# Expert phase: TensorE instruction stream regrouped to issue work for two tiles at a time with longer lags

A Trainium2 kernel in raw Bass, reviewed for correctness before it was run.

## The reference

~~~python
import numpy as np
import jax
import jax.numpy as jnp
def _softmax(x, axis=-1):
    return jax.nn.softmax(x, axis=axis)
def _gelu(x):
    return jax.nn.gelu(x, approximate=True)
def _silu(x):
    return jax.nn.silu(x)
def _sigmoid(x):
    return jax.nn.sigmoid(x)
def _layernorm(x, axis=-1, eps=1e-05):
    m = jnp.mean(x, axis=axis, keepdims=True)
    v = jnp.var(x, axis=axis, keepdims=True)
    return (x - m) / jnp.sqrt(v + eps)
def _scatter_add(tgt, idx, src, axis=0):
    return tgt.at[idx].add(src)
def _segment_sum(src, seg, n):
    return jax.ops.segment_sum(src, seg, n)
kernel_name = 'mk_adaln_d1_jaxref_r8_56bee1'
def setup_inputs(seed: int=0):
    np.random.seed(seed)
    _w = jnp.asarray
    def _L0_attn_setup():
        import jax, jax.numpy as jnp
        import numpy as np
        EPS = 1e-05
        H = 16
        def rms(x, w=None):
            y = x * jax.lax.rsqrt(jnp.mean(jnp.square(x), axis=-1, keepdims=True) + EPS)
            return y * w if w is not None else y
        def rotate_every_two(x):
            x1 = x[..., ::2]
            x2 = x[..., 1::2]
            return jnp.stack([-x2, x1], axis=-1).reshape(x.shape)
        def theta_shift(x, sin, cos):
            return x * cos + rotate_every_two(x) * sin
        def retnet_rel_pos(S, Dh):
            angle = 1.0 / 10000.0 ** jnp.linspace(0.0, 1.0, Dh // 2)
            angle = jnp.repeat(angle, 2)
            idx = jnp.arange(S, dtype=jnp.float32)
            sin = jnp.sin(idx[:, None] * angle[None, :])
            cos = jnp.cos(idx[:, None] * angle[None, :])
            decay = jnp.log(1.0 - 2.0 ** (-5.0 - jnp.arange(H, dtype=jnp.float32)))
            i = jnp.arange(S)[:, None]
            j = jnp.arange(S)[None, :]
            expnt = jnp.where(i >= j, (i - j).astype(jnp.float32)[None, :, :] * decay[:, None, None], -jnp.inf)
            mask = jnp.exp(expnt)
            mask = jnp.nan_to_num(mask)
            mask = mask / jnp.sqrt(jnp.sum(mask, axis=-1, keepdims=True))
            return (sin, cos, mask)
        key = jax.random.key(seed)
        B, S, E, F = (4, 128, 256, 1024)
        ks = jax.random.split(key, 12)
        sE = 1.0 / np.sqrt(E)
        sF = 1.0 / np.sqrt(F)
        return {'x': jax.random.normal(ks[0], (B, S, E), jnp.float32), 'q_w': jax.random.normal(ks[1], (E, E), jnp.float32) * sE, 'k_w': jax.random.normal(ks[2], (E, E), jnp.float32) * sE, 'v_w': jax.random.normal(ks[3], (E, E), jnp.float32) * sE, 'g_w': jax.random.normal(ks[4], (E, E), jnp.float32) * sE, 'out_w': jax.random.normal(ks[5], (E, E), jnp.float32) * sE, 'fc1_w': jax.random.normal(ks[6], (E, F), jnp.float32) * sE, 'fc1_b': jnp.zeros((F,), jnp.float32), 'fc2_w': jax.random.normal(ks[7], (F, E), jnp.float32) * sF, 'fc2_b': jnp.zeros((E,), jnp.float32), 'retn_norm_w': jnp.ones((E,), jnp.float32), 'final_norm_w': jnp.ones((E,), jnp.float32)}
    _L0_attn_in = _L0_attn_setup()
    def _L0_ffn_setup():
        import jax, jax.numpy as jnp
        import numpy as np
        B, S, H = (4, 128, 256)
        E, K, I, SI = (16, 4, 176, 704)
        def _silu_mul(gu, inter):
            return jax.nn.silu(gu[:, :inter]) * gu[:, inter:]
        key = jax.random.key(seed)
        ks = jax.random.split(key, 7)
        s = 0.02
        return {'hidden_states': jax.random.normal(ks[0], (B, S, H), jnp.float32), 'gate_w': jax.random.normal(ks[1], (E, H), jnp.float32) * s, 'expert_gate_up': jax.random.normal(ks[2], (E, 2 * I, H), jnp.float32) * s, 'expert_down': jax.random.normal(ks[3], (E, H, I), jnp.float32) * s, 'shared_gate_up': jax.random.normal(ks[4], (2 * SI, H), jnp.float32) * s, 'shared_down': jax.random.normal(ks[5], (H, SI), jnp.float32) * s, 'shared_gate_vec': jax.random.normal(ks[6], (1, H), jnp.float32) * s}
    _L0_ffn_in = _L0_ffn_setup()
    _L0_c = _w((lambda *s: np.random.randn(*s).astype(np.float32) * 0.05)(1, 256))
    _L0_wmod = _w((lambda *s: np.random.randn(*s).astype(np.float32) * 0.05)(256, 6 * 256) * 256 ** (-0.5))
    _d = {'L0_attn_x': _L0_attn_in['x'], 'L0_attn_q_w': _L0_attn_in['q_w'], 'L0_attn_k_w': _L0_attn_in['k_w'], 'L0_attn_v_w': _L0_attn_in['v_w'], 'L0_attn_g_w': _L0_attn_in['g_w'], 'L0_attn_out_w': _L0_attn_in['out_w'], 'L0_attn_fc1_w': _L0_attn_in['fc1_w'], 'L0_attn_fc1_b': _L0_attn_in['fc1_b'], 'L0_attn_fc2_w': _L0_attn_in['fc2_w'], 'L0_attn_fc2_b': _L0_attn_in['fc2_b'], 'L0_attn_retn_norm_w': _L0_attn_in['retn_norm_w'], 'L0_attn_final_norm_w': _L0_attn_in['final_norm_w'], 'L0_ffn_gate_w': _L0_ffn_in['gate_w'], 'L0_ffn_expert_gate_up': _L0_ffn_in['expert_gate_up'], 'L0_ffn_expert_down': _L0_ffn_in['expert_down'], 'L0_ffn_shared_gate_up': _L0_ffn_in['shared_gate_up'], 'L0_ffn_shared_down': _L0_ffn_in['shared_down'], 'L0_ffn_shared_gate_vec': _L0_ffn_in['shared_gate_vec'], 'L0_c': _L0_c, 'L0_wmod': _L0_wmod}
    _x0 = _d['L0_attn_x']
    _d['L0_attn_x'] = jax.random.normal(jax.random.fold_in(jax.random.key(seed), 1), (1, 2048, 256), dtype=_x0.dtype)
    del _x0
    return _d
def reference(L0_attn_x, L0_attn_q_w, L0_attn_k_w, L0_attn_v_w, L0_attn_g_w, L0_attn_out_w, L0_attn_fc1_w, L0_attn_fc1_b, L0_attn_fc2_w, L0_attn_fc2_b, L0_attn_retn_norm_w, L0_attn_final_norm_w, L0_ffn_gate_w, L0_ffn_expert_gate_up, L0_ffn_expert_down, L0_ffn_shared_gate_up, L0_ffn_shared_down, L0_ffn_shared_gate_vec, L0_c, L0_wmod):
    def _L0_attn_ref(x, q_w, k_w, v_w, g_w, out_w, fc1_w, fc1_b, fc2_w, fc2_b, retn_norm_w, final_norm_w):
        import jax, jax.numpy as jnp
        import numpy as np
        EPS = 1e-05
        H = 16
        def rms(x, w=None):
            y = x * jax.lax.rsqrt(jnp.mean(jnp.square(x), axis=-1, keepdims=True) + EPS)
            return y * w if w is not None else y
        def rotate_every_two(x):
            x1 = x[..., ::2]
            x2 = x[..., 1::2]
            return jnp.stack([-x2, x1], axis=-1).reshape(x.shape)
        def theta_shift(x, sin, cos):
            return x * cos + rotate_every_two(x) * sin
        def retnet_rel_pos(S, Dh):
            angle = 1.0 / 10000.0 ** jnp.linspace(0.0, 1.0, Dh // 2)
            angle = jnp.repeat(angle, 2)
            idx = jnp.arange(S, dtype=jnp.float32)
            sin = jnp.sin(idx[:, None] * angle[None, :])
            cos = jnp.cos(idx[:, None] * angle[None, :])
            decay = jnp.log(1.0 - 2.0 ** (-5.0 - jnp.arange(H, dtype=jnp.float32)))
            i = jnp.arange(S)[:, None]
            j = jnp.arange(S)[None, :]
            expnt = jnp.where(i >= j, (i - j).astype(jnp.float32)[None, :, :] * decay[:, None, None], -jnp.inf)
            mask = jnp.exp(expnt)
            mask = jnp.nan_to_num(mask)
            mask = mask / jnp.sqrt(jnp.sum(mask, axis=-1, keepdims=True))
            return (sin, cos, mask)
        B, S, E = x.shape
        Dh = E // H
        scaling = Dh ** (-0.5)
        sin, cos, mask = retnet_rel_pos(S, Dh)
        residual = x
        h = rms(x, retn_norm_w)
        q = h @ q_w
        k = h @ k_w * scaling
        v = h @ v_w
        g = h @ g_w
        def split_heads(t):
            return t.reshape(B, S, H, Dh).transpose(0, 2, 1, 3)
        q, k, v_h = (split_heads(q), split_heads(k), split_heads(v))
        qr = theta_shift(q, sin, cos)
        kr = theta_shift(k, sin, cos)
        qk = jnp.einsum('bhsd,bhtd->bhst', qr, kr) * mask
        denom = jnp.clip(jnp.abs(jax.lax.stop_gradient(jnp.sum(qk, axis=-1, keepdims=True))), 1.0, None)
        qk = qk / denom
        o = jnp.einsum('bhst,bhtd->bhsd', qk, v_h)
        o = o.transpose(0, 2, 1, 3)
        o = rms(o)
        o = o.reshape(B, S, E)
        o = jax.nn.silu(g) * o
        o = o @ out_w
        x = residual + o
        residual = x
        h = rms(x, final_norm_w)
        h = jax.nn.gelu(h @ fc1_w + fc1_b)
        h = h @ fc2_w + fc2_b
        return residual + h
    def _L0_ffn_ref(hidden_states, gate_w, expert_gate_up, expert_down, shared_gate_up, shared_down, shared_gate_vec):
        import jax, jax.numpy as jnp
        import numpy as np
        B, S, H = (4, 128, 256)
        E, K, I, SI = (16, 4, 176, 704)
        def _silu_mul(gu, inter):
            return jax.nn.silu(gu[:, :inter]) * gu[:, inter:]
        orig_shape = hidden_states.shape
        x = hidden_states.reshape(-1, H)
        router_logits = x @ gate_w.T
        routing_probs = jax.nn.softmax(router_logits.astype(jnp.float32), axis=-1)
        topk_w, topk_idx = jax.lax.top_k(routing_probs, K)
        topk_w = topk_w / topk_w.sum(axis=-1, keepdims=True)
        topk_w = topk_w.astype(x.dtype)
        combine = (jax.nn.one_hot(topk_idx, E, dtype=x.dtype) * topk_w[..., None]).sum(1)
        shared = _silu_mul(x @ shared_gate_up.T, SI) @ shared_down.T
        shared = shared * jax.nn.sigmoid(x @ shared_gate_vec.T)
        def step(acc, ew):
            w_gu, w_d, cw = ew
            h = _silu_mul(x @ w_gu.T, I)
            return (acc + h @ w_d.T * cw[:, None], None)
        acc0 = jnp.zeros_like(x)
        sparse, _ = jax.lax.scan(step, acc0, (expert_gate_up, expert_down, combine.T))
        return (shared + sparse).reshape(orig_shape)
    x = L0_attn_x
    mod = (_silu(L0_c) @ L0_wmod).reshape(L0_c.shape[0], 6, 1, -1)
    sa, ca, ga, sb, cb, gb = (mod[:, 0], mod[:, 1], mod[:, 2], mod[:, 3], mod[:, 4], mod[:, 5])
    ga = (2 * (ga >= 0) - 1) * jnp.maximum(jnp.abs(ga), 0.25)
    gb = (2 * (gb >= 0) - 1) * jnp.maximum(jnp.abs(gb), 0.25)
    h = _layernorm(x, axis=-1) * (1 + ca) + sa
    x = x + ga * _L0_attn_ref(h, L0_attn_q_w, L0_attn_k_w, L0_attn_v_w, L0_attn_g_w, L0_attn_out_w, L0_attn_fc1_w, L0_attn_fc1_b, L0_attn_fc2_w, L0_attn_fc2_b, L0_attn_retn_norm_w, L0_attn_final_norm_w)
    h = _layernorm(x, axis=-1) * (1 + cb) + sb
    x = x + gb * _L0_ffn_ref(h, L0_ffn_gate_w, L0_ffn_expert_gate_up, L0_ffn_expert_down, L0_ffn_shared_gate_up, L0_ffn_shared_down, L0_ffn_shared_gate_vec)
    return x
_drawn_inputs = setup_inputs
def setup_inputs(seed=0):
    import zlib
    import numpy as np
    out = dict(_drawn_inputs(seed))
    spreads = {'L0_attn_fc1_b': (0.0, 0.507),
     'L0_attn_fc2_b': (0.0, 0.317),
     'L0_attn_retn_norm_w': (1.0, 0.2),
     'L0_attn_final_norm_w': (1.0, 0.537)}
    factors = {'L0_ffn_gate_w': 8.0,
     'L0_ffn_expert_gate_up': 8.0,
     'L0_ffn_expert_down': 8.0,
     'L0_ffn_shared_gate_up': 8.0,
     'L0_ffn_shared_down': 8.0,
     'L0_ffn_shared_gate_vec': 8.0}
    for name, (base, spread) in spreads.items():
        noise = np.random.default_rng([zlib.crc32(name.encode()), seed]).standard_normal(out[name].shape)
        drawn = base * np.exp(spread * noise) if base else spread * noise
        out[name] = jnp.asarray(drawn.astype(out[name].dtype))
    for name, factor in factors.items():
        out[name] = (out[name] * factor).astype(out[name].dtype)
    return out
~~~

## The kernel before

This version passed the check below.

Parts that the change does not touch are left out, as marked.

~~~python
from contextlib import ExitStack
import numpy as np
import concourse.bass as bass
from concourse import mybir
F32 = mybir.dt.float32
F32R = mybir.dt.float32r
ALU = mybir.AluOpType
ACT = mybir.ActivationFunctionType
AX = mybir.AxisListType
P = 128
N = 2048
E = 256
KB = E // P
NT = N // P
H = 16
DH = E // H
PAIRS = H // 2
STRIP = 32
F = 1024
FB = F // P
NX = 16
NR = NX + 1
TOPK = 4
I = 176
IT = I - P
GU = 2 * I
SI = 704
SBLOCKS = [(0, 128), (128, 128), (256, 128), (384, 128), (512, 96), (608, 96)]
ETILES = N * TOPK // P + NX
ROW = E + 4
SPARE = N * TOPK
G = 512
NG = N // G
TPG = G // P
EPS = 1e-5
TINY = float(np.finfo(np.float32).tiny)
def shape_tables():
# ... lines 38 to 54 left out
    state_decay = np.broadcast_to(chunk[None, :, None], (P, H, DH + 1))
    return {
        "t_cos": tiled(cos), "t_sin": tiled(sin), "t_norm": tiled(norm),
        "t_decay": decay.astype(f32).reshape(P, H * P), "t_qdecay": q_decay.astype(f32), "t_vdecay": v_decay.astype(f32),
# ... lines 59 to 67 left out
def per(count, t):
    return t * count + count
def upto(t):
    return min(t + 1, NT) if isinstance(t, int) else t + 1
def build(nc, io, out):
    ctx = ExitStack()
    dram = {n: nc.dram_tensor(n, shape, F32, kind="Internal").ap() for n, shape in (
        ("dispatched", (ETILES * P, ROW)), ("results", (N * TOPK + 4 * P, E)), ("x3_rows", (N, E)), ("x4_rows", (N, E)))}
    with ctx:
        scopes = [ctx]
        def sb(name, shape, dt=F32, side="left"):
            return scopes[-1].enter_context(nc.sbuf_tensor(name, shape, dt, side=side))
        phase_sems = []
        def sem(name):
            phase_sems.append(nc.alloc_semaphore(name))
            return phase_sems[-1]
        def release_sems():
            nc.clear_and_free_semaphores(phase_sems)
# ... lines 86 to 89 left out
        def wait(eng, s, value):
            if isinstance(value, int) and value <= 0:
                return
            eng.wait_ge(s, value)
        bank = [ctx.enter_context(nc.psum_tensor(f"bank{b}", [P, 512], F32)) for b in range(8)]
# ... lines 95 to 99 left out
        s_filled = nc.alloc_semaphore("filled")
        s_down = nc.alloc_semaphore("down_in")
# ... lines 102 to 136 left out
def setup_and_attention(nc, io, scopes, sb, sem, wait, alone, bank, ident, neghalf, eps, modb, gb, h_all, x2T, wf1, wf2):
    with ExitStack() as local:
# ... lines 139 to 169 left out
        HI, LO = (q_parts[:, :, 0:2, :], k_parts[:, :, 0::2, :]), (q_parts[:, :, 2:4, :], k_parts[:, :, 1::2, :])
        def twice(heads):
            return heads.unsqueeze(2).broadcast_to([P, H, 2, DH])
        qs = sb("qs", [P, E])
        vpad = sb("vpad", [P, 2, H, STRIP])
# ... lines 175 to 193 left out
        S = {n: sem("s_" + n) for n in names}
        block = local.enter_context(nc.Block())
        x_tiles = io["L0_attn_x"].rearrange("a (t p) e -> (a t) p e", p=P)
        LAGS = 3
# ... lines 198 to 226 left out
        TABLES = [(ident, "t_ident"), (cos, "t_cos"), (sin, "t_sin"), (norm, "t_norm"), (qdecay, "t_qdecay"),
                  (vdecay, "t_vdecay"), (smask, "t_smask"), (sdecay, "t_sdecay")]
        ALL_TABLES, PREP = 16 * len(TABLES), 6
        QKVG = [(k, cols, scale) for k in range(KB) for cols, scale in ((slice(0, E), rw), (slice(E, 2 * E), rwk), (slice(2 * E, 4 * E), rw))]
        @block.scalar
        def _(act):
# ... lines 233 to 308 left out
            def body(t, p, live):
                q = 1 - p
                if isinstance(t, int):
                    high_weights(t)
                if live(1): value_gate(t - 1, q)
# ... lines 314 to 325 left out
        def _(pool):
# ... lines 327 to 392 left out
            def body(t, p, live):
                q = 1 - p
                if isinstance(t, int) and t == 5:
                    pool.wait_ge(S["w1_lo"], KB)
                if live(0): rstd_x(t, p)
# ... lines 398 to 409 left out
        def _(dve):
# ... lines 411 to 539 left out
            def body(t, p, live):
                q = 1 - p
                if isinstance(t, int):
                    low_weights(t)
                if live(0): stats(t, p)
# ... lines 545 to 560 left out
        def _(pe):
# ... lines 562 to 572 left out
            def product3(dst, lhs, rhs, start, stop):
                nc.tensor.matmul(dst, lhs[0], rhs[0], start=start, stop=False)
                nc.tensor.matmul(dst, lhs[0], rhs[1], start=False, stop=False)
                return nc.tensor.matmul(dst, lhs[1], rhs[0], start=False, stop=stop)
            def transpose_h(t, p):
                pe.wait_ge(S["hr"], per(1, t))
# ... lines 579 to 669 left out
            def body(t, p, live):
                q = 1 - p
                if isinstance(t, int) and t == LAGS:
                    pe.wait_ge(S["wo_lo"], 1)
                if live(2): state_update(t - 2, p)
# ... lines 675 to 687 left out
def mlp(nc, io, scopes, sb, sem, wait, alone, bank, ident, neghalf, eps, modb, h_all, x2T, wf1, wf2, h3T,
        rows, logits, order, chosen, before_tile, ebefore, wsg, dram, s_filled):
    with ExitStack() as local:
# ... lines 691 to 695 left out
        RING = 4
# ... lines 697 to 709 left out
        S = {n: sem("m_" + n) for n in names}
# ... lines 711 to 715 left out
        SKEW = 2
        TAIL = FB - TPG
        SCH = 2 * SI // GU
        def chunk(n):
            cols = slice(n * GU, n * GU + GU)
            return stage[:, n % 2, :, :], [w[:, :, cols] for w in wsg]
        def groups(eng, body):
            body(0, True)
# ... lines 724 to 727 left out
        def _(sp):
# ... lines 729 to 745 left out
            FILLS = ETILES // 4 // NG
# ... lines 747 to 851 left out
        def _(dve):
# ... lines 853 to 914 left out
            def body(g, first):
                for b in range(FB):
# ... lines 917 to 932 left out
                    if not first and b == FB - 1:
                        choose(g - 1, 0)
                    if b == 0 and not (isinstance(g, int) and g < 2):
                        keep_logits(g - 2, TPG - 1)
                        compare(g - 2, 1)
                    if b == 1 and not (isinstance(g, int) and g < 2):
                        choose(g - 2, 1)
            groups(nc.vector, body)
# ... lines 941 to 953 left out
        def _(pe):
# ... lines 955 to 991 left out
            def body(g, first):
                for b in range(FB):
# ... lines 994 to 996 left out
                    elif not first:
                        second_product(g - 1, FB - SKEW + b)
                    if b == 0 and not (isinstance(g, int) and g < 2):
                        route(g - 2, TPG - 1)
                    if not first and b > TAIL:
# ... lines 1002 to 1012 left out
def shared_and_dispatch(nc, io, scopes, sb, sem, wait, alone, bank, gb, weights, tile_expert, h3T, rows, logits,
                        order, chosen, before_tile, ebefore, wsg, wgu, dram, s_filled, s_down):
    INT = mybir.dt.int32
    NB = len(SBLOCKS)
    RING, SKEW = 3, 2
    with ExitStack() as local:
# ... lines 1019 to 1038 left out
        S = {n: sem("r_" + n) for n in names}
# ... lines 1040 to 1043 left out
        NCHUNKS = 3
# ... lines 1045 to 1052 left out
        def chunk(n):
            b = 2 * n
            start, m = SBLOCKS[b]
            return (io["shared_d"][start:start + 2 * m, :].rearrange("(b p) n -> p b n", p=m),
                    stage[0:m, n % 2, :, 0:E], [w[0:m, b:b + 2, :] for w in wsd])
        def arrived(n, p):
            return ((n - p) * 8 + 16)
        def expert_chunk(e, p):
            return stage[:, p, :, :], [w[:, :, e, :] for w in wgu]
        @block.sync
        def _(sp):
# ... lines 1064 to 1069 left out
            experts_gu = io["expert_gu"].rearrange("(k p) e n -> e p k n", p=P)
            def load_expert(e, i):
                wait(sp, S["w_lo"], NCHUNKS + e - 1)
                p = (NCHUNKS + i) % 2
# ... lines 1074 to 1080 left out
            def body(g, q):
                first = isinstance(g, int) and g == 0
                for i in range(TPG):
                    if not first and i == 2:
                        for n in range(TPG):
                            store_x4(g - 1, n)
                    load_expert(g * TPG + i, i)
                for i in range(TPG):
                    load_x3(g, i)
# ... lines 1090 to 1117 left out
        def _(act):
# ... lines 1119 to 1138 left out
            def body(g, q):
                for b in range(NB):
                    hidden(g, b)
                    if isinstance(g, int) and g == 0 and b == 1:
                        high_down(2)
                    if isinstance(g, int) and g == 0 and b == NB - 1:
                        exponentials()
                    if 1 <= b <= TPG:
# ... lines 1147 to 1151 left out
        def _(dve):
# ... lines 1153 to 1160 left out
            def flat(x):
                return x[:, :, :].rearrange("p t e -> p (t e)")
            def choose(t):
                chain(nc.vector.tensor_tensor(versus[:, :, :], logits[:, t, 0:NX].unsqueeze(1).broadcast_to([P, NX, NX]),
# ... lines 1165 to 1250 left out
            def body(g, q):
                for b in range(NB):
                    if b == SKEW and not (isinstance(g, int) and g == 0):
                        for i in range(TPG):
                            add_shared(g - 1, i, 1 - q)
                    if isinstance(g, int) and g == 0 and b == 0:
                        choose(NT - 3)
                    hidden(g, b)
                    if isinstance(g, int):
                        route(g, b)
                    if 1 <= b <= TPG:
# ... lines 1262 to 1267 left out
        def _(pe):
# ... lines 1269 to 1281 left out
                    for k in range(KB):
                        for i, (wn, xn_) in enumerate(((0, 0), (0, 1), (1, 0))):
                            mm = nc.tensor.matmul(dst[b % 2][0:m, :], wsg[wn][:, k, part + start:part + start + m], h3T[xn_][:, k, cols],
                                                  start=(k == 0 and i == 0), stop=(k == KB - 1 and i == 2))
                    mm.then_inc(S[done], 1)
            def second_product(g, b, q):
                n, m = g * NB + b, SBLOCKS[b][1]
                if isinstance(g, int) and g == 0:
                    pe.wait_ge(S["w_lo"], b // 2 + 1)
                pe.wait_ge(S["a_lo"], n + 1)
                if b == 0:
                    wait(pe, S["sh"], (g - 1) * TPG)
                    if isinstance(g, int) and g == 1:
                        pe.wait_ge(S["slots"], 1)
                for i in range(TPG):
                    dst = outs[q][i // 2][:, (i % 2) * E:(i % 2) * E + E]
                    for j, (an, wn) in enumerate(((0, 0), (0, 1), (1, 0))):
                        mm = nc.tensor.matmul(dst, a1[an][0:m, b % RING, i * P:i * P + P], wsd[wn][0:m, b, :],
                                              start=(b == 0 and j == 0 and i % 2 == 0), stop=(b == NB - 1 and j == 2), skip_group_check=True)
                mm.then_inc(S["fc2"], 1)
            def body(g, q):
                for b in range(NB):
                    first_product(g, b)
                    if isinstance(g, int) and g == 0 and b == 2:
                        count()
                    if b >= SKEW:
                        second_product(g, b - SKEW, q)
                    elif not (isinstance(g, int) and g == 0):
                        second_product(g - 1, NB - SKEW + b, 1 - q)
            groups(nc.tensor, body)
            for b in range(NB - SKEW, NB):
                second_product(NG - 1, b, (NG - 1) % 2)
        scopes.pop()
def experts(nc, io, scopes, sb, sem, wait, alone, bank, ident, gb, tile_expert, wgu, rows, dram, s_down):
    INT = mybir.dt.int32
    XR, YR = 8, 4
    with ExitStack() as local:
        scopes.append(local)
        wda = [sb(f"wda_{n}", [P, NX, E], F32R) for n in ("hi", "lo")]
        wdb = [sb(f"wdb_{n}", [IT, NX, E], F32R) for n in ("hi", "lo")]
        stage = sb("d_stage", [P, 2, 4, E])
        xe = sb("xe", [P, XR, ROW])
        xT = [sb(f"xT_{n}", [P, 2, KB, P], F32R) for n in ("hi", "lo")]
        sg = sb("e_sg", [P, 2, I])
        hx = sb("hx", [P, 2, 2 * P])
        hT = [sb(f"e_hT_{n}", [P, 4, 2 * P], F32R) for n in ("hi", "lo")]
        yb = sb("yb", [P, YR, E])
        names = "x4_in st_in0 st_in1 w_hi w_lo zero xT_ps x_hi x_lo gu_ps sg hx hT_ps h_hi h_lo y_ps y".split()
        S = {n: sem("e_" + n) for n in names}
        s_in = [sem(f"e_in{r}") for r in range(XR)]
        s_sent = [sem(f"e_sent{r}") for r in range(YR)]
        t_bank, gu_bank, hT_bank, y_bank = bank[0:2], bank[2:4], bank[4:6], bank[6:8]
        dispatched = dram["dispatched"].rearrange("(j p) c -> j p c", p=P)
        NCH = 8
        LAG = 4
        def chunk(n):
            e = 4 * (n % 4)
            if n < 4:
                return rows[:, e:e + 4, 0:E], [x[:, e:e + 4, :] for x in wda]
            return stage[0:IT, n % 2, :, :], [x[:, e:e + 4, :] for x in wdb]
        def sent(j, r):
            return (j - r % YR) * (16 // YR) + 16
        def pipeline(eng, body):
            for t in range(XR):
                body(t, t % XR, lambda lag, t=t: t - lag >= 0)
            with eng.Fori(1, ETILES // XR) as j:
                for r in range(XR):
                    body(j * XR + r, r, lambda lag: True)
            for t in range(ETILES, ETILES + LAG):
                body(t, t % XR, lambda lag, t=t: t - lag < ETILES)
        with nc.Block() as block:
            @block.sync
            def _(sp):
                def load_down(n):
                    if n >= 6:
                        sp.wait_ge(S["w_lo"], n - 1)
                    sp.dma_start(chunk(n)[0], io["expert_d"][P:I, 4 * (n - 4):4 * (n - 4) + 4, :]).then_inc(S[f"st_in{n % 2}"], 16)
                load_down(4)
                load_down(5)
                def body(j, r, live):
                    if live(0):
                        wait(sp, s_sent[r % YR], sent(j - XR, r))
                        sp.dma_start(xe[:, r, :], dispatched[j, :, :]).then_inc(s_in[r], 16)
                    if isinstance(j, int) and j in (2, 3):
                        load_down(j + 4)
                    if isinstance(j, int) and j == XR - 1:
                        sp.wait_ge(S["w_lo"], 4)
                        sp.dma_start(rows[:, :, 0:E], dram["x4_rows"].rearrange("(t p) e -> p t e", p=P)).then_inc(S["x4_in"], 16)
                pipeline(nc.sync, body)
                sp.wait_ge(S["x4_in"], 16)
            @block.gpsimd
            def _(pool):
                nc.gpsimd.memset(hx[:, :, :], 0.0).then_inc(S["zero"], 1)
                def send(j, r):
                    pool.wait_ge(S["y"], per(1, j))
                    alone(pool)
                    pool.indirect_dma_start(out=dram["results"], out_offset=bass.IndirectOffsetOnAxis(ap=xe[:, r, E:E + 1].bitcast(INT), axis=0),
                                            in_=yb[:, r % YR, :], in_offset=None).then_inc(s_sent[r % YR], 16)
                def body(j, r, live):
                    if live(LAG): send(j - LAG, (r - LAG) % XR)
                pipeline(nc.gpsimd, body)
                for r in range(YR):
                    pool.wait_ge(s_sent[r], 16 * ETILES // YR)
            @block.scalar
            def _(act):
                def high_w(n):
                    if n < 4:
                        act.wait_ge(s_down, 16)
                    else:
                        act.wait_ge(S[f"st_in{n % 2}"], (n // 2 - 1) * 16)
                    st, dst = chunk(n)
                    nc.scalar.copy(dst[0], st).then_inc(S["w_hi"], 1)
                def high_x(j, p):
                    act.wait_ge(S["xT_ps"], per(1, j))
                    wait(act, S["gu_ps"], per(1, j - 2))
                    nc.scalar.copy(xT[0][:, p, :, :], t_bank[p][:, 0:E]).then_inc(S["x_hi"], 1)
                def silu(j, p):
                    act.wait_ge(S["gu_ps"], per(1, j))
                    wait(act, S["hx"], per(1, j - 2))
                    nc.scalar.activation(sg[:, p, :], gu_bank[p][:, 0:I], ACT.Silu).then_inc(S["sg"], 1)
                def high_h(j, p, q):
                    act.wait_ge(S["hT_ps"], per(1, j))
                    wait(act, S["y_ps"], per(1, j - 4))
                    nc.scalar.copy(hT[0][:, q, :], hT_bank[p][:, 0:2 * P]).then_inc(S["h_hi"], 1)
                def body(j, r, live):
                    if isinstance(j, int) and j < 4:
                        high_w(2 * j)
                        high_w(2 * j + 1)
                    if live(0): high_x(j, r % 2)
                    if live(1): silu(j - 1, (r - 1) % 2)
                    if live(2): high_h(j - 2, r % 2, (r - 2) % 4)
                pipeline(nc.scalar, body)
            @block.vector
            def _(dve):
                def low_w(n):
                    dve.wait_ge(S["w_hi"], n + 1)
                    st, dst = chunk(n)
                    nc.vector.tensor_tensor(dst[1], st, dst[0].bitcast(F32), ALU.subtract).then_inc(S["w_lo"], 1)
                dve.wait_ge(S["zero"], 1)
                def low_x(j, p):
                    dve.wait_ge(S["x_hi"], per(1, j))
                    nc.vector.tensor_tensor(xT[1][:, p, :, :].rearrange("p k s -> p (k s)"), t_bank[p][:, 0:E],
                                            xT[0][:, p, :, :].bitcast(F32).rearrange("p k s -> p (k s)"), ALU.subtract).then_inc(S["x_lo"], 1)
                def product(j, p):
                    dve.wait_ge(S["sg"], per(1, j))
                    wait(dve, S["hT_ps"], per(1, j - 2))
                    nc.vector.tensor_tensor(hx[:, p, 0:I], sg[:, p, :], gu_bank[p][:, I:GU], ALU.mult).then_inc(S["hx"], 1)
                def low_h(j, p, q):
                    dve.wait_ge(S["h_hi"], per(1, j))
                    nc.vector.tensor_tensor(hT[1][:, q, :], hT_bank[p][:, 0:2 * P], hT[0][:, q, :].bitcast(F32), ALU.subtract).then_inc(S["h_lo"], 1)
                def result(j, r):
                    dve.wait_ge(S["y_ps"], per(1, j))
                    wait(dve, s_sent[r % YR], sent(j - YR, r))
                    nc.vector.tensor_tensor(yb[:, r % YR, :], y_bank[r % 2][:, 0:E], gb[:, :], ALU.mult).then_inc(S["y"], 1)
                def body(j, r, live):
                    if isinstance(j, int) and j < 4:
                        low_w(2 * j)
                        low_w(2 * j + 1)
                    if live(0): low_x(j, r % 2)
                    if live(1): product(j - 1, (r - 1) % 2)
                    if live(2): low_h(j - 2, r % 2, (r - 2) % 4)
                    if live(LAG): result(j - LAG, (r - LAG) % XR)
                pipeline(nc.vector, body)
            @block.tensor
            def _(pe):
                def transpose_x(j, r):
                    pe.wait_ge(s_in[r], (j - r) * (16 // XR) + 16)
                    wait(pe, S["x_lo"], per(1, j - 2))
                    for k in range(KB):
                        tr = nc.tensor.transpose(t_bank[r % 2][:, k * P:k * P + P], xe[:, r, k * P:k * P + P], ident[:, :])
                    tr.then_inc(S["xT_ps"], 1)
                expert_reg = [nc.tensor.alloc_register(f"expert{r}") for r in range(XR)]
                def load_expert(j, r):
                    nc.tensor.reg_load(expert_reg[r], tile_expert[0:1, bass.ds(j, 1)])
                def expert(r):
                    return nc.s_assert_within(nc.tensor.snap(expert_reg[r]), 0, NX - 1, skip_runtime_bounds_check_because="tile_expert is computed as at most NX - 1")
                def gate_up(j, p, e):
                    pe.wait_ge(S["x_lo"], per(1, j))
                    wait(pe, S["hx"], per(1, j - 2))
                    for k in range(KB):
                        for i, (xn_, wn) in enumerate(((0, 0), (0, 1), (1, 0))):
                            mm = nc.tensor.matmul(gu_bank[p][:, 0:GU], xT[xn_][:, p, k, :], wgu[wn][:, k, e, :],
                                                  start=(k == 0 and i == 0), stop=(k == KB - 1 and i == 2))
                    mm.then_inc(S["gu_ps"], 1)
                def transpose_h(j, p):
                    pe.wait_ge(S["hx"], per(1, j))
                    wait(pe, S["h_lo"], per(1, j - 2))
                    for k in range(2):
                        tr = nc.tensor.transpose(hT_bank[p][:, k * P:k * P + P], hx[:, p, k * P:k * P + P], ident[:, :])
                    tr.then_inc(S["hT_ps"], 1)
                def down(j, r, e):
                    p = r % 2
                    pe.wait_ge(S["h_lo"], per(1, j))
                    wait(pe, S["y"], per(1, j - 2))
                    for k, (m, w) in enumerate(((P, wda), (IT, wdb))):
                        for i, (hn, wn) in enumerate(((0, 0), (0, 1), (1, 0))):
                            mm = nc.tensor.matmul(y_bank[p][:, 0:E], hT[hn][0:m, r % 4, k * P:k * P + P], w[wn][0:m, e, :],
                                                  start=(k == 0 and i == 0), stop=(k == 1 and i == 2))
                    mm.then_inc(S["y_ps"], 1)
                def body(j, r, live):
                    if live(0): load_expert(j, r)
                    if live(0): transpose_x(j, r)
                    if live(1): gate_up(j - 1, (r - 1) % 2, expert((r - 1) % XR))
                    if isinstance(j, int) and j == LAG:
                        pe.wait_ge(S["w_lo"], NCH)
                    if live(LAG): down(j - LAG, (r - LAG) % XR, expert((r - LAG) % XR))
                    if live(2): transpose_h(j - 2, r % 2)
                pipeline(nc.tensor, body)
        scopes.pop()
def combine(nc, scopes, sb, sem, wait, weights, rows, dram, out):
    R = 4
    with ExitStack() as local:
        scopes.append(local)
        ys, acc = sb("ys", [P, R, TOPK, E]), sb("acc", [P, R, E])
        s_ys = [sem(f"c_ys{r}") for r in range(R)]
        s_out = [sem(f"c_out{r}") for r in range(R)]
        s_sum = [sem(f"c_sum{k}") for k in range(TOPK)]
        res = dram["results"][0:N * TOPK, :].rearrange("(k t p) e -> t p k e", k=TOPK, p=P)
        out_tiles = out.rearrange("a (t p) e -> (a t) p e", p=P)
        with nc.Block() as block:
            def rounds(eng, body):
                body(0)
                with eng.Fori(1, NT // R) as j:
                    body(j * R)
            @block.sync
            def _(sp):
                def load(t):
                    for r in range(R):
                        wait(sp, s_sum[TOPK - 1], t + r - R + 1)
                        sp.dma_start(ys[:, r, :, :], res[t + r, :, :, :]).then_inc(s_ys[r], 16)
                rounds(nc.sync, load)
            @block.scalar
            def _(act):
                def store(t):
                    for r in range(R):
                        act.wait_ge(s_sum[TOPK - 1], t + r + 1)
                        act.dma_start(out_tiles[t + r, :, :], acc[:, r, :]).then_inc(s_out[r], 16)
                rounds(nc.scalar, store)
                for r in range(R):
                    act.wait_ge(s_out[r], 16 * NT // R)
            @block.vector
            def _(dve):
                def add(t, r, k):
                    if k == 0:
                        dve.wait_ge(s_ys[r], t * 4 + 16)
                        wait(dve, s_out[r], t * 4)
                    else:
                        dve.wait_ge(s_sum[k - 1], t + r + 1)
                    nc.vector.scalar_tensor_tensor(acc[:, r, :], ys[:, r, k, :], weights[:, k, bass.ds(t + r, 1)],
                                                   rows[:, t + r, 0:E] if k == 0 else acc[:, r, :], ALU.mult, ALU.add).then_inc(s_sum[k], 1)
                def sum_round(t):
                    for r in range(0, R, 2):
                        for k in range(TOPK):
                            add(t, r, k)
                            add(t, r + 1, k)
                rounds(nc.vector, sum_round)
        scopes.pop()
_INS = ['L0_attn_x', 'L0_attn_q_w', 'L0_attn_k_w', 'L0_attn_v_w', 'L0_attn_g_w', 'L0_attn_out_w', 'L0_attn_fc1_w',
        'L0_attn_fc1_b', 'L0_attn_fc2_w', 'L0_attn_fc2_b', 'L0_attn_retn_norm_w', 'L0_attn_final_norm_w', 'L0_c', 'L0_wmod']
def kernel(**inputs):
    import concourse.bacc as _bacc
    from concourse.bass_utils import run_bass_kernel_spmd as _run
    nc = _bacc.Bacc("TRN2", target_bir_lowering=False, num_devices=1)
    arrays = {name: np.ascontiguousarray(inputs[name]) for name in _INS}
    for name in ("L0_c", "L0_attn_retn_norm_w", "L0_attn_final_norm_w", "L0_attn_fc1_b"):
        arrays[name] = np.ascontiguousarray(arrays[name].reshape(-1, P).T)
    arrays["router_w"] = np.ascontiguousarray(np.concatenate([inputs["L0_ffn_gate_w"], inputs["L0_ffn_shared_gate_vec"]]).T)
    flat = lambda a: np.ascontiguousarray(a)
    arrays["expert_gu"] = flat(np.transpose(inputs["L0_ffn_expert_gate_up"], (2, 0, 1)))
    arrays["expert_d"] = flat(np.transpose(inputs["L0_ffn_expert_down"], (2, 0, 1)))
    arrays["shared_gu"] = flat(np.transpose(inputs["L0_ffn_shared_gate_up"]))
    arrays["shared_d"] = flat(np.transpose(inputs["L0_ffn_shared_down"]))
    arrays.update(shape_tables())
    io = {n: nc.dram_tensor(n, a.shape, mybir.dt.from_np(a.dtype), kind="ExternalInput").ap() for n, a in arrays.items()}
    out = nc.dram_tensor("out", (1, N, E), F32, kind="ExternalOutput").ap()
    build(nc, io, out)
    r = _run(nc, [arrays], core_ids=[0])
    return r.results[0]["out"]
~~~

## The change

The change reorders the TensorE program of the expert phase so that each odd step handles a pair of tiles and even steps emit nothing. Each paired step issues two input transposes, then two hidden transposes, two gate/up products and two down products. Gate/up now lags the input transpose by two tiles and the hidden transpose lags by four. The aim is longer runs of like work on TensorE, with ScalarE and VectorE results ready before they are needed. Arithmetic, banks, semaphores and the other engines' programs stay as they were.

~~~diff
--- before.py
+++ after.py
@@ -1478,15 +1478,21 @@
                             mm = nc.tensor.matmul(y_bank[p][:, 0:E], hT[hn][0:m, r % 4, k * P:k * P + P], w[wn][0:m, e, :],
                                                   start=(k == 0 and i == 0), stop=(k == 1 and i == 2))
                     mm.then_inc(S["y_ps"], 1)
                 def body(j, r, live):
-                    if live(0): load_expert(j, r)
-                    if live(0): transpose_x(j, r)
-                    if live(1): gate_up(j - 1, (r - 1) % 2, expert((r - 1) % XR))
-                    if isinstance(j, int) and j == LAG:
+                    if r % 2 == 0:
+                        return
+                    for n in (1, 0):
+                        if live(n): load_expert(j - n, r - n)
+                        if live(n): transpose_x(j - n, r - n)
+                    for n in (1, 0):
+                        if live(n + 4): transpose_h(j - n - 4, (r - n) % 2)
+                    for n in (1, 0):
+                        if live(n + 2): gate_up(j - n - 2, (r - n) % 2, expert((r - n - 2) % XR))
+                    if isinstance(j, int) and j == LAG + 1:
                         pe.wait_ge(S["w_lo"], NCH)
-                    if live(LAG): down(j - LAG, (r - LAG) % XR, expert((r - LAG) % XR))
-                    if live(2): transpose_h(j - 2, r % 2)
+                    for n in (1, 0):
+                        if live(n + LAG): down(j - n - LAG, (r - n - LAG) % XR, expert((r - n - LAG) % XR))
                 pipeline(nc.tensor, body)
         scopes.pop()
 def combine(nc, scopes, sb, sem, wait, weights, rows, dram, out):
     R = 4
~~~

## The check

The check is the build for the chip, then a run in the instruction-level simulator with its race detector on. The run must end, and the outputs must be finite and agree with the reference within bounds. The ways it can end:

A. it passes
B. a data race: two accesses to the same memory (SBUF, PSUM or DRAM) that nothing orders, a PSUM bank conflict among them
C. a semaphore race: a wait that different increments can meet, or an increment or clear that is not ordered with a wait and can change what the wait sees
D. deadlock or hang: instructions wait on each other for ever, whether the build finds the cycle, the simulator stops, or the run times out
E. NaN or inf turns up in an output or on the way
F. wrong values: finite, but they differ from the reference by more than the check allows
G. a read of memory that was never written or still holds another tile's data, or an access out of bounds
H. the build refuses the kernel: no space, an operand or instruction that the hardware rules do not allow, or a check of the builder such as low-precision accumulation
I. the chip stops the program with an error

## The review, before the run

**Coverage of tiles.** `ETILES` is 64 + 16 = 80, `XR` is 8 and `LAG` is 4.
- The prologue acts at t = 1, 3, 5, 7, the loop at odd r, and the epilogue at 81 and 83.
- Step 81 does `transpose_h` and `down` for 76 and 77, and `gate_up` for 78 and 79. Step 83 does `transpose_h` and `down` for 78 and 79.
- Every stage therefore covers tiles 0 to 79 once, in order, so total increments match the waits.

**Indices.** These are safe.
- `(r - n) % 2` is the tile's parity for lags 2 and 4.
- `expert((r - n - 2) % XR)` and `expert((r - n - LAG) % XR)` name the register loaded for that tile. Each register is reloaded 8 tiles later, after its last use at lag 5.
- `r - n` is never negative, because r is odd.

**Buffer reuse.** This is safe; the waits inside the stages are unchanged.
- `t_bank` is rewritten after `x_lo` of j-2.
- `xT` is rewritten after `gu_ps` of j-2.
- `gu_bank` is rewritten after `hx` of j-2.
- `hT_bank` is rewritten after `h_lo` of j-2.
- `y_bank` is rewritten after `y` of j-2.
- `start` and `stop` flags and operands are untouched, so values would be the same if the program ran through.

**Progress.** This deserves the least trust. The other four engines still run one tile per step at the old lags: ACT does `high_x(j)`, `silu(j-1)`, `high_h(j-2)`, and DVE does `low_x(j)`, `product(j-1)`, `low_h(j-2)`, `result(j-4)`. All are in-order streams. TensorE now places `transpose_x` of two later tiles ahead of the work those streams wait for.

First tight spot, TensorE step t = 3. The order is `transpose_x(2)`, `transpose_x(3)`, `gate_up(0)`, `gate_up(1)`.
- `transpose_x(3)` waits `pe.wait_ge(s_in[r], ...)`, that is `s_in[3] >= 16`.
- SP issues `xe` loads 0, 1, 2 and then, at j = 2, `load_down(6)`. That does `sp.wait_ge(S["w_lo"], n - 1)`, so `w_lo >= 5`. The load of tile 3 comes after it in SP's program.
- DVE emits two `low_w` per body. Bodies 0 and 1 bring `w_lo` to 4, and the fifth, `low_w(4)`, opens body 2. Body 1 ends with `product(0)`, which waits `sg >= 1`.
- ACT produces that `sg` in `silu(0)`, which waits `gu_ps >= 1`.
- `gu_ps` becomes 1 in `gate_up(0)`, which TensorE reaches only after `transpose_x(3)`.

The circle closes: PE waits for SP, SP for DVE, DVE for ACT, and ACT for PE. Nothing else increments these semaphores. Before the change `gate_up(0)` followed `transpose_x(1)`, so only tiles 0 and 1 had to be loaded.

A second circle would bite at t = 5 even if SP loaded everything early.
- `transpose_x(5)` does `wait(pe, S["x_lo"], per(1, j - 2))`, which is `x_lo >= 4`.
- That is `low_x(3)`, which needs `x_hi >= 4` from `high_x(3)` in ACT body 3.
- ACT body 2 ends with `high_h(0)`, which waits `hT_ps >= 1`.
- `transpose_h(0)` now comes after `transpose_x(5)` on TensorE; before, it was issued in step 2.

So the t_bank depth of two cannot carry the new lag of four on the hidden transpose while ACT keeps a lag of two.

**Races before the stop.** None found. Up to `transpose_x(2)`, every handover of `t_bank` and `xT` is covered by `xT_ps`, `x_hi` and `x_lo`. Each semaphore that takes part has one incrementing engine, or one DMA slot.

**Build.** Slices, dtypes and allocations are unchanged. The early `return` on even r only emits nothing. Expressions such as `j - n - LAG` are the same kind as before.

The Trainium skill's "Debugging Trainium Hangs" page names an unsatisfiable set of semaphore waits as a usual cause of a kernel-level hang, and that is what the trace shows.

Chances: A 2%, B 1%, C 1%, D 94%, E 0%, F 1%, G 0%, H 1%, I 0%.

Forecast: D

## The result

The version deadlocked.

~~~text
DeadlockException: Deadlock detected!
simulate(): machine quiescent with 17 timeline(s) still parked — deadlock:
  core 0 I-6289: parked on SemWait { wait: SyncWait { sync_type: semaphore, id: 106, ant_name: Some("e_w_lo"), wait_mode: sem_ge_imm, wait_value: Some(5), wait_reg: None }, receive_overhead_ns: 0 }
  core 0 I-6387: parked on SemWait { wait: SyncWait { sync_type: semaphore, id: 118, ant_name: Some("e_y"), wait_mode: sem_ge_imm, wait_value: Some(1), wait_reg: None }, receive_overhead_ns: 8 }
  core 0 I-6508: parked on SemWait { wait: SyncWait { sync_type: semaphore, id: 111, ant_name: Some("e_gu_ps"), wait_mode: sem_ge_imm, wait_value: Some(1), wait_reg: None }, receive_overhead_ns: 8 }
  core 0 I-6510: parked on DeviceAcquire { device: Engine { engine: Activation, component: WAIT_STAGE }, role: OTHER, parts: DeviceParts { mask: 65535, mode: 0 } }
  core 0 I-6512: parked on DeviceAcquire { device: Engine { engine: Activation, component: WAIT_STAGE }, role: OTHER, parts: DeviceParts { mask: 65535, mode: 0 } }
  core 0 I-6514: parked on DeviceAcquire { device: Engine { engine: Activation, component: WAIT_STAGE }, role: OTHER, parts: DeviceParts { mask: 65535, mode: 0 } }
  core 0 I-6698: parked on SemWait { wait: SyncWait { sync_type: semaphore, id: 112, ant_name: Some("e_sg"), wait_mode: sem_ge_imm, wait_value: Some(1), wait_reg: None }, receive_overhead_ns: 7 }
  core 0 I-6700: parked on DeviceAcquire { device: Engine { engine: DVE, component: WAIT_STAGE }, role: OTHER, parts: DeviceParts { mask: 65535, mode: 0 } }
  core 0 I-6702: parked on DeviceAcquire { device: Engine { engine: DVE, component: WAIT_STAGE }, role: OTHER, parts: DeviceParts { mask: 65535, mode: 0 } }
  core 0 I-6704: parked on DeviceAcquire { device: Engine { engine: DVE, component: WAIT_STAGE }, role: OTHER, parts: DeviceParts { mask: 65535, mode: 0 } }
  core 0 I-6706: parked on DeviceAcquire { device: Engine { engine: DVE, component: WAIT_STAGE }, role: OTHER, parts: DeviceParts { mask: 65535, mode: 0 } }
  core 0 I-6708: parked on DeviceAcquire { device: Engine { engine: DVE, component: WAIT_STAGE }, role: OTHER, parts: DeviceParts { mask: 65535, mode: 0 } }
  core 0 I-6710: parked on DeviceAcquire { device: Engine { engine: DVE, component: WAIT_STAGE }, role: OTHER, parts: DeviceParts { mask: 65535, mode: 0 } }
  core 0 I-6712: parked on DeviceAcquire { device: Engine { engine: DVE, component: WAIT_STAGE }, role: OTHER, parts: DeviceParts { mask: 65535, mode: 0 } }
[cut]
~~~

## The repair

A later version passed the same check. Against the failing version:

~~~diff
--- before.py
+++ after.py
@@ -1341,50 +1341,53 @@
             return stage[0:IT, n % 2, :, :], [x[:, e:e + 4, :] for x in wdb]
         def sent(j, r):
             return (j - r % YR) * (16 // YR) + 16
         def pipeline(eng, body):
             for t in range(XR):
                 body(t, t % XR, lambda lag, t=t: t - lag >= 0)
             with eng.Fori(1, ETILES // XR) as j:
                 for r in range(XR):
                     body(j * XR + r, r, lambda lag: True)
-            for t in range(ETILES, ETILES + LAG):
+            for t in range(ETILES, ETILES + LAG + 2):
                 body(t, t % XR, lambda lag, t=t: t - lag < ETILES)
         with nc.Block() as block:
             @block.sync
             def _(sp):
                 def load_down(n):
                     if n >= 6:
                         sp.wait_ge(S["w_lo"], n - 1)
                     sp.dma_start(chunk(n)[0], io["expert_d"][P:I, 4 * (n - 4):4 * (n - 4) + 4, :]).then_inc(S[f"st_in{n % 2}"], 16)
                 load_down(4)
                 load_down(5)
                 def body(j, r, live):
                     if live(0):
                         wait(sp, s_sent[r % YR], sent(j - XR, r))
                         sp.dma_start(xe[:, r, :], dispatched[j, :, :]).then_inc(s_in[r], 16)
-                    if isinstance(j, int) and j in (2, 3):
-                        load_down(j + 4)
                     if isinstance(j, int) and j == XR - 1:
+                        load_down(6)
+                        load_down(7)
                         sp.wait_ge(S["w_lo"], 4)
                         sp.dma_start(rows[:, :, 0:E], dram["x4_rows"].rearrange("(t p) e -> p t e", p=P)).then_inc(S["x4_in"], 16)
                 pipeline(nc.sync, body)
                 sp.wait_ge(S["x4_in"], 16)
             @block.gpsimd
             def _(pool):
                 nc.gpsimd.memset(hx[:, :, :], 0.0).then_inc(S["zero"], 1)
                 def send(j, r):
                     pool.wait_ge(S["y"], per(1, j))
                     alone(pool)
                     pool.indirect_dma_start(out=dram["results"], out_offset=bass.IndirectOffsetOnAxis(ap=xe[:, r, E:E + 1].bitcast(INT), axis=0),
                                             in_=yb[:, r % YR, :], in_offset=None).then_inc(s_sent[r % YR], 16)
                 def body(j, r, live):
-                    if live(LAG): send(j - LAG, (r - LAG) % XR)
+                    if r % 2 == 0:
+                        return
+                    for n in (1, 0):
+                        if live(n + LAG): send(j - n - LAG, (r - n - LAG) % XR)
                 pipeline(nc.gpsimd, body)
                 for r in range(YR):
                     pool.wait_ge(s_sent[r], 16 * ETILES // YR)
             @block.scalar
             def _(act):
                 def high_w(n):
                     if n < 4:
                         act.wait_ge(s_down, 16)
                     else:
@@ -1401,21 +1404,26 @@
                     nc.scalar.activation(sg[:, p, :], gu_bank[p][:, 0:I], ACT.Silu).then_inc(S["sg"], 1)
                 def high_h(j, p, q):
                     act.wait_ge(S["hT_ps"], per(1, j))
                     wait(act, S["y_ps"], per(1, j - 4))
                     nc.scalar.copy(hT[0][:, q, :], hT_bank[p][:, 0:2 * P]).then_inc(S["h_hi"], 1)
                 def body(j, r, live):
                     if isinstance(j, int) and j < 4:
                         high_w(2 * j)
                         high_w(2 * j + 1)
-                    if live(0): high_x(j, r % 2)
-                    if live(1): silu(j - 1, (r - 1) % 2)
-                    if live(2): high_h(j - 2, r % 2, (r - 2) % 4)
+                    if r % 2 == 0:
+                        return
+                    for n in (1, 0):
+                        if live(n): high_x(j - n, (r - n) % 2)
+                    for n in (1, 0):
+                        if live(n + 4): high_h(j - n - 4, (r - n) % 2, (r - n) % 4)
+                    for n in (1, 0):
+                        if live(n + 2): silu(j - n - 2, (r - n) % 2)
                 pipeline(nc.scalar, body)
             @block.vector
             def _(dve):
                 def low_w(n):
                     dve.wait_ge(S["w_hi"], n + 1)
                     st, dst = chunk(n)
                     nc.vector.tensor_tensor(dst[1], st, dst[0].bitcast(F32), ALU.subtract).then_inc(S["w_lo"], 1)
                 dve.wait_ge(S["zero"], 1)
                 def low_x(j, p):
@@ -1431,22 +1439,28 @@
                     nc.vector.tensor_tensor(hT[1][:, q, :], hT_bank[p][:, 0:2 * P], hT[0][:, q, :].bitcast(F32), ALU.subtract).then_inc(S["h_lo"], 1)
                 def result(j, r):
                     dve.wait_ge(S["y_ps"], per(1, j))
                     wait(dve, s_sent[r % YR], sent(j - YR, r))
                     nc.vector.tensor_tensor(yb[:, r % YR, :], y_bank[r % 2][:, 0:E], gb[:, :], ALU.mult).then_inc(S["y"], 1)
                 def body(j, r, live):
                     if isinstance(j, int) and j < 4:
                         low_w(2 * j)
                         low_w(2 * j + 1)
-                    if live(0): low_x(j, r % 2)
-                    if live(1): product(j - 1, (r - 1) % 2)
-                    if live(2): low_h(j - 2, r % 2, (r - 2) % 4)
-                    if live(LAG): result(j - LAG, (r - LAG) % XR)
+                    if r % 2 == 0:
+                        return
+                    for n in (1, 0):
+                        if live(n): low_x(j - n, (r - n) % 2)
+                    for n in (1, 0):
+                        if live(n + 4): low_h(j - n - 4, (r - n) % 2, (r - n) % 4)
+                    for n in (1, 0):
+                        if live(n + 2): product(j - n - 2, (r - n) % 2)
+                    for n in (1, 0):
+                        if live(n + LAG): result(j - n - LAG, (r - n - LAG) % XR)
                 pipeline(nc.vector, body)
             @block.tensor
             def _(pe):
                 def transpose_x(j, r):
                     pe.wait_ge(s_in[r], (j - r) * (16 // XR) + 16)
                     wait(pe, S["x_lo"], per(1, j - 2))
                     for k in range(KB):
                         tr = nc.tensor.transpose(t_bank[r % 2][:, k * P:k * P + P], xe[:, r, k * P:k * P + P], ident[:, :])
                     tr.then_inc(S["xT_ps"], 1)
~~~

## Which parts matter

Each of these was run through the same check:

- the repair without its part at lines 1350 to 1350 (from `for t in range(ETILES, ETILES + LAG):`) of the failing version: passed the check
- the repair without its part at lines 1365 to 1368 (from `if isinstance(j, int) and j in (2, 3):`) of the failing version: passed the check
- the repair without its part at lines 1381 to 1381 (from `if live(LAG): send(j - LAG, (r - LAG) % XR)`) of the failing version: passed the check
- only the part of the repair at lines 1350 to 1350 (from `for t in range(ETILES, ETILES + LAG):`) of the failing version: deadlocked, as before
- only the part of the repair at lines 1365 to 1368 (from `if isinstance(j, int) and j in (2, 3):`) of the failing version: deadlocked, as before
- only the part of the repair at lines 1381 to 1381 (from `if live(LAG): send(j - LAG, (r - LAG) % XR)`) of the failing version: deadlocked, as before

## Why

**The fault.** The changed TensorE `body` puts `transpose_x` of two further tiles ahead of the work that ScalarE and VectorE still expect one tile per step. Their bodies kept the old order: `silu(j - 1, ...)`, `high_h(j - 2, ...)`, `product(j - 1, ...)`, `low_h(j - 2, ...)`.

**The ring that stopped the run**, each engine in its own program order:

- TensorE, prologue step t = 3: `transpose_x(2)`, `transpose_x(3)`, `gate_up(0)`, `gate_up(1)`. No `gate_up` comes earlier, because `live(n + 2)` is false at t = 1. `transpose_x(3)` first needs `s_in[3]` at 16.
- SP: the `xe` load of tile 2, then `load_down(6)`, then the load of tile 3. `load_down(6)` runs `sp.wait_ge(S["w_lo"], n - 1)`, which needs 5.
- VectorE: bodies 0 and 1 hold `low_w` 0 to 3. Body 1 ends with `product(0)`, and `low_w(4)` opens body 2. So `w_lo` stands at 4 while `product(0)` waits for `sg` to reach 1.
- ScalarE: body 1 ends with `silu(0)`, which needs `gu_ps` at 1. Only `gate_up(0)` supplies that, and it stands behind `transpose_x(3)`.

The printed lines fit: `e_w_lo` at 5 (SP), `e_gu_ps` at 1 (ScalarE) and `e_sg` at 1 (VectorE). `e_y` at 1 is the Pool `send(0)`, a bystander. The `WAIT_STAGE` lines are instructions queued behind these waits. The printed part stops before any TensorE line, so TensorE's place comes from the code.

**A second ring** lies behind the first. At TensorE step t = 5, `transpose_x(5)` comes before `transpose_h(0)` and needs `x_lo` at 4. That is `low_x(3)`, which needs `high_x(3)`. ScalarE reaches `high_x(3)` in body 3, after `high_h(0)` in body 2, and `high_h(0)` needs `hT_ps` from `transpose_h(0)`.

**What the runs decide.** Moving `load_down(6)` and `load_down(7)` to `j == XR - 1` puts the first eight tile loads ahead of any `w_lo` wait on SP, which breaks the first ring. That part alone still deadlocked, as the second ring predicts; its parked list is not shown. The full repair without that part passed, so it is not needed.

The longer epilogue and the Pool rewrite are not needed either: dropping each passed, and each alone deadlocked. Steps 84 and 85 emit nothing, since 85 - 5 is already 80.

**What cures it.** By trace it is the paired bodies on ScalarE and VectorE. `silu` and `product` move to lag 2 and 3, and `high_h` and `low_h` to lag 4 and 5.

- At body 1, VectorE now does only `low_w(2)`, `low_w(3)`, `low_x(0)` and `low_x(1)`. It then reaches `low_w(4)` without `product(0)`, so SP gets its 5 even with `load_down` left in place.
- At body 3, `high_x(3)` and `low_x(3)` come before any `high_h` or `low_h`, so `transpose_x(5)` is fed.

This is a real cure: the in-order streams now agree, and no wait was weakened.

**Not settled.** Dropping the ScalarE part or the VectorE part, and keeping only those two (which leaves out all three spare parts together), were not run. Giving TensorE its old order back is the other obvious remedy; the version before the change passed.

## On a chip

It would hang on a chip too: the ring is fixed by the order of instructions in each engine's stream and by semaphore counts, not by timing. This rests on the code and on the Trainium skill's page "Debugging Trainium Hangs", which names unsatisfiable semaphore waits as a cause of kernel hangs; no chip run is shown.

## The review in hindsight

The review was right, in both the letter and the mechanism. The deciding step was to write down SP's order next to TensorE's: "The load of tile 3 comes after it in SP's program." With `w_lo` counted to 4 before `product(0)`, the ring closed. The printed waits on `e_w_lo` at 5, `e_gu_ps` at 1 and `e_sg` at 1 are the ones it named.

Its second circle, "A second circle would bite at t = 5 even if SP loaded everything early", also holds up. The run with only the `load_down` move still deadlocked, and with every early tile load free that circle is what the code leaves. Checking that each wait inside the stages was unchanged, and then asking separately whether the streams could progress, kept the safe data handovers from hiding the stall. No real flaw found.

## What to carry to other kernels

When one engine's stream in a software pipeline is regrouped or given longer lags, write the first few steps of every other engine beside it and check that each wait's producer is not queued behind the waiter, directly or through a chain of other engines' waits. Include the DMA-issuing engine and any one-off loads threaded into the prologue, since here a weight load stood in front of a tile load. After breaking one ring, trace on for the next: the `load_down` move alone broke the first here, and the run still deadlocked.
